# A change to a kernel

A Trainium2 kernel in raw Bass. Each change is traced through the code before it is run; then its result is given, and at the end why.

## The inputs

From the reference program:

~~~python
kernel_name = 'mk_cond_resid_d1_seqx_r2_45fdf4'
_drawn_inputs = setup_inputs
def setup_inputs(seed: int=0):
    np.random.seed(seed)
    _w = jnp.asarray
    def _rec_inputs():
        import jax
        import jax.numpy as jnp
        _rk = jax.random.key(seed)
        x = -0.000125 + 0.9999 * jax.random.normal(jax.random.fold_in(_rk, 1), (32, 512, 512), jnp.float32)
        _lenS = 512 - jax.random.randint(jax.random.fold_in(_rk, 7), (32,), 0, max(1, 512 // 4) + 1, jnp.int32)
        _lenS2 = 512 - jax.random.randint(jax.random.fold_in(_rk, 8), (32,), 0, max(1, 512 // 4) + 1, jnp.int32)
        cond_1024 = -0.00493535 + 1.00056 * jax.random.normal(jax.random.fold_in(_rk, 11), (32, 512), jnp.float32)
        return (x, cond_1024)
    x, cond_1024 = _rec_inputs()
    def _L0_cond_setup():
        import jax, jax.numpy as jnp
        import numpy as np
        import math
        N, T, D, H = (64, 256, 512, 512)
        key = jax.random.key(seed)
        k1, k2, k3, k4 = jax.random.split(key, 4)
        x = jax.random.normal(k1, (N, T, D), dtype=jnp.float32)
        h0 = jax.random.normal(k2, (N, H), dtype=jnp.float32)
        Wx = jax.random.normal(k3, (D, 4 * H), dtype=jnp.float32) / math.sqrt(D)
        Wh = jax.random.normal(k4, (H, 4 * H), dtype=jnp.float32) / math.sqrt(H)
        b = jnp.zeros((4 * H,), dtype=jnp.float32)
        return {'x': x, 'h0': h0, 'Wx': Wx, 'Wh': Wh, 'b': b}
    _L0_cond_all = _L0_cond_setup()
    _L0_cond_in = {k: v for k, v in _L0_cond_all.items() if k in ('Wx', 'Wh', 'b')}
    del _L0_cond_all
    return {'x': x, 'cond_1024': cond_1024, 'L0_cond_Wx': _L0_cond_in['Wx'], 'L0_cond_Wh': _L0_cond_in['Wh'], 'L0_cond_b': _L0_cond_in['b']}
def setup_inputs(seed=0):
    import zlib
    import numpy as np
    out = dict(_drawn_inputs(seed))
    spreads = {'L0_cond_b': (0.0, 0.1)}
    factors = {}
    for name, (base, spread) in spreads.items():
        noise = np.random.default_rng([zlib.crc32(name.encode()), seed]).standard_normal(out[name].shape)
        drawn = base * np.exp(spread * noise) if base else spread * noise
        out[name] = jnp.asarray(drawn.astype(out[name].dtype))
    for name, factor in factors.items():
        out[name] = (out[name] * factor).astype(out[name].dtype)
    return out
~~~

## The kernel

This version passes the check below.

~~~python
from contextlib import ExitStack
import concourse.bass as bass
from concourse import mybir
ALU = mybir.AluOpType
ACT = mybir.ActivationFunctionType
F32 = mybir.dt.float32
F16 = mybir.dt.float16
P = 128
GATES = 4
WSCALE = 64.0
CHUNK = 8
GROUP = 4
SLOTS = 4
def lstm_residual(nc, x, h0, w_x, w_h, bias, out):
    N, T, D = x.shape
    H = h0.shape[1]
    J = D // P
    assert D == H and J * N == P and w_x.shape[1] == GATES * H
    G = GATES * P
    RING = CHUNK * SLOTS
    CHUNKS = T // CHUNK
    assert T % CHUNK == 0 and CHUNK == 2 * GROUP and CHUNKS > SLOTS
    X_DMA = 16 * J
    UNSCALE = 1.0 / WSCALE
    x_v = [x[:, :, j * P:(j + 1) * P] for j in range(J)]
    out_v = [out[:, :, j * P:(j + 1) * P] for j in range(J)]
    w_v = [[w[j * P + k * N:j * P + (k + 1) * N, :] for j in range(J)] for w in (w_x, w_h) for k in range(J)]
    with ExitStack() as ctx:
        def sb(name, shape, dt):
            return ctx.enter_context(nc.sbuf_tensor(name, shape, dt))
        def psum(name, shape, dt):
            return ctx.enter_context(nc.psum_tensor(name, shape, dt))
        def sem(name):
            return ctx.enter_context(nc.semaphore(name))
        w_hi = sb("w_hi", [P, 2, J, J, G], F16)
        w_lo = sb("w_lo", [P, 2, J, J, G], F16)
        w_raw = sb("w_raw", [P, 2 * J, GATES * H], F32)
        bias_raw = sb("bias_raw", [P, G], F32)
        zeros = sb("zeros", [P, G], F16)
        x_ring = sb("x_ring", [P, RING * P], F32)
        h0_raw = sb("h0_raw", [P, P], F32)
        x_hi = sb("x_hi", [P, GROUP * P], F16)
        x_lo = sb("x_lo", [P, GROUP * P], F16)
        xT = sb("xT", [P, 2, 2, GROUP, P], F16)
        h_hi = sb("h_hi", [P, P], F16)
        h_lo = sb("h_lo", [P, P], F16)
        h_full = sb("h_full", [P, GROUP, P], F32)
        hT_hi = sb("hT_hi", [P, P], F16)
        hT_lo = sb("hT_lo", [P, P], F16)
        i_f = sb("i_f", [P, 2 * P], F32)
        g_gate = sb("g_gate", [P, P], F32)
        o_gate = sb("o_gate", [P, P], F32)
        c_state = sb("c_state", [P, P], F32)
        i_g = sb("i_g", [P, P], F32)
        f_c = sb("f_c", [P, P], F32)
        tanh_c = sb("tanh_c", [P, P], F32)
        gates = [psum(f"gates{p}", [P, G], F32) for p in range(2)]
        w_loaded = [sem(f"w_loaded{n}") for n in range(2 * J)]
        w_loaded_pool = [sem(f"w_loaded_pool{n}") for n in range(2 * J)]
        bias_loaded = sem("bias_loaded")
        h0_loaded = sem("h0_loaded")
        x_loaded = sem("x_loaded")
        out_stored = sem("out_stored")
        w_hi_ready = sem("w_hi_ready")
        w_lo_ready = sem("w_lo_ready")
        zeros_ready = sem("zeros_ready")
        banks_open = sem("banks_open")
        c_zeroed = sem("c_zeroed")
        x_hi_ready = sem("x_hi_ready")
        x_lo_ready = sem("x_lo_ready")
        xT_ready = sem("xT_ready")
        seeded = sem("seeded")
        gates_ready = sem("gates_ready")
        if_ready = sem("if_ready")
        g_ready = sem("g_ready")
        o_ready = sem("o_ready")
        i_g_ready = sem("i_g_ready")
        c_ready = sem("c_ready")
        tanh_c_ready = sem("tanh_c_ready")
        h_hi_ready = sem("h_hi_ready")
        h_full_ready = sem("h_full_ready")
        h_lo_ready = sem("h_lo_ready")
        hT_hi_ready = sem("hT_hi_ready")
        hT_lo_ready = sem("hT_lo_ready")
        out_ready = sem("out_ready")
        block = ctx.enter_context(nc.Block())
        def steps(engine, step, begin=0):
            with nc.Fori(begin, CHUNKS - 1, engines=(engine,), hint_back_edge=True) as c:
                for s in range(CHUNK):
                    step(c, s, CHUNK)
            for s in range(CHUNK):
                step(CHUNKS - 1, s, CHUNK - 1 - s)
        def ring_of(group):
            return bass.ds(group % (RING // GROUP) * (GROUP * P), GROUP * P)
        @block.sync
        def _(sp):
            def in_ring(j, slot, first=0, count=CHUNK):
                rows = x_ring[j * N:(j + 1) * N, bass.ds(slot * (CHUNK * P) + first * P, count * P)]
                return rows.rearrange("n (t f) -> n t f", f=P)
            def load_x(slot, t0):
                for j in range(J):
                    sp.dma_start(in_ring(j, slot), x_v[j][:, bass.ds(t0, CHUNK), :]).then_inc(x_loaded, 16)
            def store(slot, t0, first=0, count=CHUNK):
                for j in range(J):
                    sp.dma_start(out_v[j][:, bass.ds(t0 + first, count), :],
                                 in_ring(j, slot, first, count)).then_inc(out_stored, 16)
            def load_w(n):
                for j in range(J // 2):
                    sp.dma_start(w_raw[j * N:(j + 1) * N, n, :], w_v[n][j]).then_inc(w_loaded[n], 16)
            def chunk(c, loads=True):
                slot, t_out, t_in = c % SLOTS, c * CHUNK, (c + SLOTS) * CHUNK
                if not isinstance(c, int):
                    slot, t_out, t_in = sp.snap(slot), sp.snap(t_out), sp.snap(t_in)
                sp.wait_ge(out_ready, c * CHUNK + CHUNK)
                store(slot, t_out)
                if loads:
                    sp.wait_ge(x_loaded, (c + SLOTS) * X_DMA)
                    sp.wait_ge(out_stored, c * X_DMA + X_DMA)
                    load_x(slot, t_in)
            load_x(0, 0)
            for n in range(J):
                load_w(n)
            for j in range(J):
                src = bias.rearrange("(o g f) -> o g f", o=1, g=GATES)[:, :, j * P:(j + 1) * P]
                sp.dma_start(bias_raw[j * N:(j + 1) * N, :].rearrange("p (g f) -> p g f", g=GATES),
                             src.broadcast_to([N, GATES, P])).then_inc(bias_loaded, 16)
            for n in range(J, 2 * J):
                load_w(n)
            for c in range(1, SLOTS):
                sp.wait_ge(x_loaded, c * X_DMA)
                load_x(c, c * CHUNK)
            with sp.Fori(0, CHUNKS - SLOTS) as c:
                chunk(c)
            for c in range(CHUNKS - SLOTS, CHUNKS - 1):
                chunk(c, loads=False)
            for first in range(0, CHUNK, GROUP):
                sp.wait_ge(out_ready, T - CHUNK + first + GROUP)
                store((CHUNKS - 1) % SLOTS, T - CHUNK, first, GROUP)
            sp.wait_ge(out_stored, (CHUNKS + 1) * X_DMA)
        @block.gpsimd
        def _(pool):
            for n in range(2 * J):
                for j in range(J // 2, J):
                    pool.dma_start(w_raw[j * N:(j + 1) * N, n, :], w_v[n][j]).then_inc(w_loaded_pool[n], 16)
        @block.tensor
        def _(pe):
            def add(bank, stationary, w, which, k):
                for j in range(J):
                    mm = nc.tensor.matmul(gates[bank][j * N:(j + 1) * N, :], stationary, w[:, which, k, j, :],
                                          start=False, stop=False, skip_group_check=True)
                return mm
            def project(t, s):
                slot, r = (s // GROUP) % 2, s % GROUP
                for part, w in ((0, w_hi), (0, w_lo), (1, w_hi)):
                    for k in range(J):
                        add(s % 2, xT[:, slot, part, r, k * N:(k + 1) * N], w, 0, k)
            def first(hi, lo, which):
                for k in range(J):
                    rows = slice(k * N, (k + 1) * N)
                    pe.wait_ge(w_hi_ready, (which * J + k + 1) * J)
                    add(0, hi[:, rows], w_hi, which, k)
                    add(0, lo[:, rows], w_hi, which, k)
                    pe.wait_ge(w_lo_ready, (which * J + k + 1) * J)
                    mm = add(0, hi[:, rows], w_lo, which, k)
                return mm
            def recur(t, s):
                now = t + 1 if isinstance(t, int) else pe.snap(t + 1)
                pe.wait_ge(hT_hi_ready, now)
                for w in (w_hi, w_lo):
                    for k in range(J):
                        add(s % 2, hT_hi[:, k * N:(k + 1) * N], w, 1, k)
                pe.wait_ge(hT_lo_ready, now)
                for k in range(J):
                    mm = add(s % 2, hT_lo[:, k * N:(k + 1) * N], w_hi, 1, k)
                mm.then_inc(gates_ready, 1)
            def step(c, s, left):
                t = c * CHUNK + s
                recur(t, s)
                if left:
                    if (s + 1) % GROUP == 0:
                        pe.wait_ge(xT_ready, t + (1 + GROUP))
                    pe.wait_ge(seeded, t + 2)
                    project(t + 1, (s + 1) % CHUNK)
            pe.wait_ge(zeros_ready, 1)
            for p in range(2):
                mm = nc.tensor.matmul(gates[p][:, :], zeros[:, 0:P], zeros[:, :], start=True, stop=True)
            mm.then_inc(banks_open, 1)
            pe.wait_ge(seeded, 1)
            pe.wait_ge(xT_ready, GROUP)
            first(xT[:, 0, 0, 0, :], xT[:, 0, 1, 0, :], 0)
            pe.wait_ge(hT_hi_ready, 1)
            pe.wait_ge(hT_lo_ready, 1)
            first(hT_hi, hT_lo, 1).then_inc(gates_ready, 1)
            pe.wait_ge(seeded, 2)
            project(1, 1)
            for s in range(1, CHUNK):
                step(0, s, CHUNK)
            steps(mybir.EngineType.PE, step, begin=1)
        @block.scalar
        def _(act):
            def seed(t, s):
                nc.scalar.activation(gates[s % 2][:, :], bias_raw[:, :], ACT.Copy, scale=WSCALE).then_inc(seeded, 1)
            def cast_x(group):
                nc.scalar.activation(x_hi[:, :], x_ring[:, ring_of(group)], ACT.Copy).then_inc(x_hi_ready, GROUP)
            def step(c, s, left):
                t = c * CHUNK + s
                act.wait_ge(gates_ready, t + 1)
                bank = gates[s % 2]
                nc.scalar.activation(i_f[:, :], bank[:, 0:2 * P], ACT.Sigmoid,
                                     scale=UNSCALE).then_inc(if_ready, 1)
                nc.scalar.activation(g_gate[:, :], bank[:, 3 * P:4 * P], ACT.Tanh,
                                     scale=UNSCALE).then_inc(g_ready, 1)
                nc.scalar.activation(o_gate[:, :], bank[:, 2 * P:3 * P], ACT.Sigmoid,
                                     scale=UNSCALE).then_inc(o_ready, 1)
                act.wait_ge(c_ready, t + 1)
                nc.scalar.activation(tanh_c[:, :], c_state[:, :], ACT.Tanh).then_inc(tanh_c_ready, 1)
                if left >= 2:
                    act.wait_ge(o_ready, t + 1)
                    seed(t + 2, s + 2)
                if s % GROUP == 0 and left >= GROUP:
                    if (s + GROUP) % CHUNK == 0:
                        act.wait_ge(x_loaded, (t + (GROUP + CHUNK)) * (X_DMA // CHUNK))
                    cast_x(c * 2 + (s // GROUP + 1))
            def split_hi(n):
                act.wait_ge(w_loaded[n], 16 * (J // 2))
                act.wait_ge(w_loaded_pool[n], 16 * (J // 2))
                src = w_raw[:, n, :].rearrange("p (g j f) -> p j g f", g=GATES, j=J)
                dst = w_hi[:, n // J, n % J, :, :].rearrange("p j (g f) -> p j g f", g=GATES)
                for j in range(J):
                    nc.scalar.activation(dst[:, j, :, :], src[:, j, :, :], ACT.Copy,
                                         scale=WSCALE).then_inc(w_hi_ready, 1)
            act.dma_start(h0_raw[:, :], h0.rearrange("n (j f) -> j n f", j=J)).then_inc(h0_loaded, 16)
            act.preload_act_table_set("sigmoid_and_others")
            act.wait_ge(x_loaded, X_DMA)
            cast_x(0)
            for n in range(J):
                split_hi(n)
            act.wait_ge(bias_loaded, 16 * J)
            act.wait_ge(banks_open, 1)
            seed(0, 0)
            seed(1, 1)
            for n in range(J, 2 * J):
                split_hi(n)
            steps(mybir.EngineType.Activation, step)
        @block.vector
        def _(dve):
            def split_x(group):
                dve.wait_ge(x_hi_ready, group * GROUP + GROUP)
                nc.vector.tensor_tensor(x_lo[:, :], x_ring[:, ring_of(group)], x_hi[:, :],
                                        ALU.subtract).then_inc(x_lo_ready, GROUP)
            def transpose_x(part, slot):
                src = (x_hi, x_lo)[part]
                return nc.vector.transpose(xT[:, slot, part, :, :].rearrange("p r m -> p (r m)"), src[:, :])
            def transpose_h(ready, part, to, done, count):
                dve.wait_ge(ready, count)
                nc.vector.transpose(to[:, :], part[:, :]).then_inc(done, 1)
            def step(c, s, left):
                t, group = c * CHUNK + s, c * 2 + s // GROUP
                now = t + 1 if isinstance(t, int) else dve.snap(t + 1)
                h_now = h_full[:, s % GROUP, :]
                dve.wait_ge(if_ready, now)
                nc.vector.tensor_tensor(f_c[:, :], i_f[:, P:2 * P], c_state[:, :], ALU.mult)
                dve.wait_ge(g_ready, now)
                nc.vector.tensor_tensor(i_g[:, :], i_f[:, 0:P], g_gate[:, :], ALU.mult).then_inc(i_g_ready, 1)
                dve.wait_ge(i_g_ready, now)
                nc.vector.tensor_tensor(c_state[:, :], i_g[:, :], f_c[:, :], ALU.add).then_inc(c_ready, 1)
                dve.wait_ge(tanh_c_ready, now)
                if left:
                    nc.vector.tensor_tensor(h_hi[:, :], o_gate[:, :], tanh_c[:, :],
                                            ALU.mult).then_inc(h_hi_ready, 1)
                    transpose_h(h_hi_ready, h_hi, hT_hi, hT_hi_ready, t + 2)
                nc.vector.tensor_tensor(h_now, o_gate[:, :], tanh_c[:, :], ALU.mult).then_inc(h_full_ready, 1)
                dve.wait_ge(h_full_ready, now)
                if left:
                    nc.vector.tensor_tensor(h_lo[:, :], h_now, h_hi[:, :], ALU.subtract).then_inc(h_lo_ready, 1)
                    transpose_h(h_lo_ready, h_lo, hT_lo, hT_lo_ready, t + 2)
                r, slot = s % GROUP, (s // GROUP + 1) % 2
                if left >= GROUP - r:
                    if r == 0:
                        split_x(group + 1)
                    if r == 1:
                        transpose_x(0, slot)
                    if r == 2:
                        dve.wait_ge(x_lo_ready, t + (GROUP + GROUP - r))
                        transpose_x(1, slot).then_inc(xT_ready, GROUP)
                if r == GROUP - 1:
                    ring = x_ring[:, ring_of(group)]
                    nc.vector.tensor_tensor(ring, ring, h_full[:, :, :].rearrange("p r f -> p (r f)"),
                                            ALU.add).then_inc(out_ready, GROUP)
            def split_lo(n):
                src = w_raw[:, n, :].rearrange("p (g j f) -> p j g f", g=GATES, j=J)
                hi = w_hi[:, n // J, n % J, :, :].rearrange("p j (g f) -> p j g f", g=GATES)
                lo = w_lo[:, n // J, n % J, :, :].rearrange("p j (g f) -> p j g f", g=GATES)
                for j in range(J):
                    dve.wait_ge(w_hi_ready, n * J + j + 1)
                    nc.vector.scalar_tensor_tensor(out=lo[:, j, :, :], in0=src[:, j, :, :], scalar=WSCALE,
                                                   in1=hi[:, j, :, :], op0=ALU.mult,
                                                   op1=ALU.subtract).then_inc(w_lo_ready, 1)
            nc.vector.memset(zeros[:, :], 0.0).then_inc(zeros_ready, 1)
            nc.vector.memset(c_state[:, :], 0.0).then_inc(c_zeroed, 1)
            dve.wait_ge(h0_loaded, 16)
            nc.vector.tensor_copy(h_hi[:, :], h0_raw[:, :]).then_inc(h_hi_ready, 1)
            transpose_h(h_hi_ready, h_hi, hT_hi, hT_hi_ready, 1)
            nc.vector.tensor_tensor(h_lo[:, :], h0_raw[:, :], h_hi[:, :], ALU.subtract).then_inc(h_lo_ready, 1)
            transpose_h(h_lo_ready, h_lo, hT_lo, hT_lo_ready, 1)
            split_x(0)
            transpose_x(0, 0)
            dve.wait_ge(x_lo_ready, GROUP)
            transpose_x(1, 0).then_inc(xT_ready, GROUP)
            for n in range(2 * J):
                split_lo(n)
            dve.wait_ge(c_zeroed, 1)
            steps(mybir.EngineType.DVE, step)
_INS = ['x', 'cond_1024', 'L0_cond_Wx', 'L0_cond_Wh', 'L0_cond_b']
def kernel(**inputs):
    import numpy as _np
    import concourse.bacc as _bacc
    from concourse import mybir as _mybir
    from concourse.bass_utils import run_bass_kernel_spmd as _run
    nc = _bacc.Bacc("TRN2", target_bir_lowering=False, num_devices=1)
    arrays, args = {}, []
    for name in _INS:
        a = _np.ascontiguousarray(inputs[name])
        arrays[f"in_{name}_dram"] = a
        args.append(nc.dram_tensor(f"in_{name}_dram", a.shape, _mybir.dt.from_np(a.dtype), kind="ExternalInput").ap())
    o = nc.dram_tensor("out_0_dram", inputs['x'].shape, _mybir.dt.float32, kind="ExternalOutput").ap()
    lstm_residual(nc, *args, o)
    r = _run(nc, [arrays], core_ids=[0])
    return r.results[0]["out_0_dram"]
~~~

## The check

Each version is built for the chip and then run in the instruction-level simulator with its race detector on. The run must end, and the outputs must be finite and agree with the reference within bounds. A version can fail by a data race, a semaphore race, a deadlock, NaN or inf, wrong values, a read of memory that it has not written, or a refusal by the build. The simulator fills memory that was never written with NaN and refuses most reads of bytes that still belong to an earlier tile.

## Change 1, to the kernel above

~~~diff
--- before.py
+++ after.py
@@ -11,15 +11,22 @@
 CHUNK = 8
 GROUP = 4
 SLOTS = 4
+BODY = 4
+P_A11, P_S1, P_S2, P_A12, P_S3, P_S4, P_A22 = range(7)
+EARLY, LATE = slice(0, 3), slice(3, 7)
+A11, S1, S2, A21, A12, S3, S4, A22 = range(8)
+F_EARLY, F_LATE = slice(0, 3), slice(4, 8)
 def lstm_residual(nc, x, h0, w_x, w_h, bias, out):
     N, T, D = x.shape
     H = h0.shape[1]
     J = D // P
     assert D == H and J * N == P and w_x.shape[1] == GATES * H
     G = GATES * P
+    HALF = G // 2
+    B = P // 2
     RING = CHUNK * SLOTS
     CHUNKS = T // CHUNK
-    assert T % CHUNK == 0 and CHUNK == 2 * GROUP and CHUNKS > SLOTS
+    assert T % CHUNK == 0 and CHUNK == 2 * GROUP and CHUNKS > SLOTS and GROUP == 4 and BODY == 4
     X_DMA = 16 * J
     UNSCALE = 1.0 / WSCALE
     x_v = [x[:, :, j * P:(j + 1) * P] for j in range(J)]
@@ -32,16 +39,21 @@
             return ctx.enter_context(nc.psum_tensor(name, shape, dt))
         def sem(name):
             return ctx.enter_context(nc.semaphore(name))
-        w_hi = sb("w_hi", [P, 2, J, J, G], F16)
-        w_lo = sb("w_lo", [P, 2, J, J, G], F16)
+        xw_hi = sb("xw_hi", [P, 7, 2, J, HALF], F16)
+        xw_lo = sb("xw_lo", [P, 7, 2, J, HALF], F16)
+        hw_hi = sb("hw_hi", [P, J, J, G], F16)
+        hw_lo = sb("hw_lo", [P, J, J, G], F16)
         w_raw = sb("w_raw", [P, 2 * J, GATES * H], F32)
         bias_raw = sb("bias_raw", [P, G], F32)
+        bias_diff = sb("bias_diff", [P, HALF], F32)
         zeros = sb("zeros", [P, G], F16)
         x_ring = sb("x_ring", [P, RING * P], F32)
         h0_raw = sb("h0_raw", [P, P], F32)
-        x_hi = sb("x_hi", [P, GROUP * P], F16)
-        x_lo = sb("x_lo", [P, GROUP * P], F16)
-        xT = sb("xT", [P, 2, 2, GROUP, P], F16)
+        x_now = sb("x_now", [P, GROUP * P], F32)
+        x_blocks = sb("x_blocks", [P, 2, 2, 8, B], F32)
+        xT_hi = sb("xT_hi", [P, 2, 7, B], F16)
+        xT_lo = sb("xT_lo", [P, 2, 7, B], F16)
+        s1t1 = sb("s1t1", [P, HALF], F32)
         h_hi = sb("h_hi", [P, P], F16)
         h_lo = sb("h_lo", [P, P], F16)
         h_full = sb("h_full", [P, GROUP, P], F32)
@@ -54,23 +66,44 @@
         i_g = sb("i_g", [P, P], F32)
         f_c = sb("f_c", [P, P], F32)
         tanh_c = sb("tanh_c", [P, P], F32)
-        gates = [psum(f"gates{p}", [P, G], F32) for p in range(2)]
+        if_even = [psum(f"if_even{p}", [P, G], F32) for p in range(2)]
+        if_odd = [psum(f"if_odd{p}", [P, G], F32) for p in range(2)]
+        og_even = psum("og_even", [P, G], F32)
+        og_odd = psum("og_odd", [P, G], F32)
+        s1t1_sum = psum("s1t1_sum", [P, G], F32)
         w_loaded = [sem(f"w_loaded{n}") for n in range(2 * J)]
         w_loaded_pool = [sem(f"w_loaded_pool{n}") for n in range(2 * J)]
         bias_loaded = sem("bias_loaded")
         h0_loaded = sem("h0_loaded")
         x_loaded = sem("x_loaded")
         out_stored = sem("out_stored")
-        w_hi_ready = sem("w_hi_ready")
-        w_lo_ready = sem("w_lo_ready")
+        w_diff_ready = sem("w_diff_ready")
+        xw_hi_ready = [sem(f"xw_hi_ready{n}") for n in range(7)]
+        xw_lo_ready = [sem(f"xw_lo_ready{n}") for n in range(7)]
+        hw_hi_ready = sem("hw_hi_ready")
+        hw_lo_ready = sem("hw_lo_ready")
+        bias_diff_ready = sem("bias_diff_ready")
         zeros_ready = sem("zeros_ready")
         banks_open = sem("banks_open")
         c_zeroed = sem("c_zeroed")
-        x_hi_ready = sem("x_hi_ready")
-        x_lo_ready = sem("x_lo_ready")
-        xT_ready = sem("xT_ready")
+        x_now_ready = sem("x_now_ready")
+        x_blocks_ready = sem("x_blocks_ready")
+        early_hi_ready = sem("early_hi_ready")
+        early_ready = sem("early_ready")
+        late_hi_ready = sem("late_hi_ready")
+        late_ready = sem("late_ready")
+        a11_done = sem("a11_done")
+        s1_done = sem("s1_done")
+        s2_done = sem("s2_done")
+        s3_done = sem("s3_done")
+        a22_done = sem("a22_done")
         seeded = sem("seeded")
-        gates_ready = sem("gates_ready")
+        if_even_ready = sem("if_even_ready")
+        s1t1_ready = sem("s1t1_ready")
+        og_even_ready = sem("og_even_ready")
+        og_odd_ready = sem("og_odd_ready")
+        if_gates_ready = sem("if_gates_ready")
+        og_gates_ready = sem("og_gates_ready")
         if_ready = sem("if_ready")
         g_ready = sem("g_ready")
         o_ready = sem("o_ready")
@@ -84,12 +117,12 @@
         hT_lo_ready = sem("hT_lo_ready")
         out_ready = sem("out_ready")
         block = ctx.enter_context(nc.Block())
-        def steps(engine, step, begin=0):
-            with nc.Fori(begin, CHUNKS - 1, engines=(engine,), hint_back_edge=True) as c:
-                for s in range(CHUNK):
-                    step(c, s, CHUNK)
-            for s in range(CHUNK):
-                step(CHUNKS - 1, s, CHUNK - 1 - s)
+        def steps(engine, step, body=CHUNK, begin=0):
+            with nc.Fori(begin, T // body - 1, engines=(engine,), hint_back_edge=True) as c:
+                for s in range(body):
+                    step(c * body + s, s, body, c)
+            for s in range(body):
+                step(T - body + s, s, body - 1 - s, T // body - 1)
         def ring_of(group):
             return bass.ds(group % (RING // GROUP) * (GROUP * P), GROUP * P)
         @block.sync
@@ -104,9 +137,6 @@
                 for j in range(J):
                     sp.dma_start(out_v[j][:, bass.ds(t0 + first, count), :],
                                  in_ring(j, slot, first, count)).then_inc(out_stored, 16)
-            def load_w(n):
-                for j in range(J // 2):
-                    sp.dma_start(w_raw[j * N:(j + 1) * N, n, :], w_v[n][j]).then_inc(w_loaded[n], 16)
             def chunk(c, loads=True):
                 slot, t_out, t_in = c % SLOTS, c * CHUNK, (c + SLOTS) * CHUNK
                 if not isinstance(c, int):
@@ -118,14 +148,9 @@
                     sp.wait_ge(out_stored, c * X_DMA + X_DMA)
                     load_x(slot, t_in)
             load_x(0, 0)
-            for n in range(J):
-                load_w(n)
-            for j in range(J):
-                src = bias.rearrange("(o g f) -> o g f", o=1, g=GATES)[:, :, j * P:(j + 1) * P]
-                sp.dma_start(bias_raw[j * N:(j + 1) * N, :].rearrange("p (g f) -> p g f", g=GATES),
-                             src.broadcast_to([N, GATES, P])).then_inc(bias_loaded, 16)
-            for n in range(J, 2 * J):
-                load_w(n)
+            for n in range(2 * J):
+                for j in range(J // 2):
+                    sp.dma_start(w_raw[j * N:(j + 1) * N, n, :], w_v[n][j]).then_inc(w_loaded[n], 16)
             for c in range(1, SLOTS):
                 sp.wait_ge(x_loaded, c * X_DMA)
                 load_x(c, c * CHUNK)
@@ -144,118 +169,241 @@
                     pool.dma_start(w_raw[j * N:(j + 1) * N, n, :], w_v[n][j]).then_inc(w_loaded_pool[n], 16)
         @block.tensor
         def _(pe):
-            def add(bank, stationary, w, which, k):
+            def product(bank, n, pair, first=0, last=6, start=False):
+                for g in range(first, last):
+                    part, k = divmod(g, 2)
+                    x_part, w_part = ((xT_hi, xw_hi), (xT_hi, xw_lo), (xT_lo, xw_hi))[part]
+                    for j in range(J):
+                        mm = nc.tensor.matmul(bank[j * N:(j + 1) * N, 0:HALF], x_part[:, pair, n, k * N:(k + 1) * N],
+                                              w_part[:, n, k, j, :], start=start and g == 0, stop=False,
+                                              skip_group_check=True)
+                return mm
+            def recur_add(bank, half, hT, w, k):
                 for j in range(J):
-                    mm = nc.tensor.matmul(gates[bank][j * N:(j + 1) * N, :], stationary, w[:, which, k, j, :],
+                    mm = nc.tensor.matmul(bank[j * N:(j + 1) * N, 0:HALF], hT[:, k * N:(k + 1) * N],
+                                          w[:, k, j, half * HALF:(half + 1) * HALF],
                                           start=False, stop=False, skip_group_check=True)
                 return mm
-            def project(t, s):
-                slot, r = (s // GROUP) % 2, s % GROUP
-                for part, w in ((0, w_hi), (0, w_lo), (1, w_hi)):
+            def recur(t, s, weights=False):
+                now = t + 1 if isinstance(t, int) else pe.snap(t + 1)
+                banks = (if_odd[s // 2 % 2], og_odd) if s % 2 else (if_even[s // 2 % 2], og_even)
+                pe.wait_ge(hT_hi_ready, now)
+                if weights:
+                    pe.wait_ge(hw_lo_ready, J)
+                for half in range(2):
+                    for w in (hw_hi, hw_lo):
+                        for k in range(J):
+                            recur_add(banks[half], half, hT_hi, w, k)
+                    if not half:
+                        pe.wait_ge(hT_lo_ready, now)
                     for k in range(J):
-                        add(s % 2, xT[:, slot, part, r, k * N:(k + 1) * N], w, 0, k)
-            def first(hi, lo, which):
-                for k in range(J):
-                    rows = slice(k * N, (k + 1) * N)
-                    pe.wait_ge(w_hi_ready, (which * J + k + 1) * J)
-                    add(0, hi[:, rows], w_hi, which, k)
-                    add(0, lo[:, rows], w_hi, which, k)
-                    pe.wait_ge(w_lo_ready, (which * J + k + 1) * J)
-                    mm = add(0, hi[:, rows], w_lo, which, k)
-                return mm
-            def recur(t, s):
-                now = t + 1 if isinstance(t, int) else pe.snap(t + 1)
-                pe.wait_ge(hT_hi_ready, now)
-                for w in (w_hi, w_lo):
-                    for k in range(J):
-                        add(s % 2, hT_hi[:, k * N:(k + 1) * N], w, 1, k)
-                pe.wait_ge(hT_lo_ready, now)
-                for k in range(J):
-                    mm = add(s % 2, hT_lo[:, k * N:(k + 1) * N], w_hi, 1, k)
-                mm.then_inc(gates_ready, 1)
-            def step(c, s, left):
-                t = c * CHUNK + s
-                recur(t, s)
-                if left:
-                    if (s + 1) % GROUP == 0:
-                        pe.wait_ge(xT_ready, t + (1 + GROUP))
-                    pe.wait_ge(seeded, t + 2)
-                    project(t + 1, (s + 1) % CHUNK)
+                        mm = recur_add(banks[half], half, hT_lo, hw_hi, k)
+                    mm.then_inc((if_gates_ready, og_gates_ready)[half], 1)
+            def open_pair(q, p):
+                pe.wait_ge(seeded, q + 1)
+                pe.wait_ge(early_ready, q + 1)
+                product(if_odd[p], P_A11, p).then_inc(a11_done, 1)
+            def middle(q, p, weights=False):
+                if weights:
+                    pe.wait_ge(xw_lo_ready[P_S1], 1)
+                else:
+                    pe.wait_ge(s1t1_ready, q)
+                product(s1t1_sum, P_S1, p, start=True).then_inc(s1_done, 1)
+                if weights:
+                    pe.wait_ge(xw_lo_ready[P_S2], 1)
+                pe.wait_ge(if_even_ready, q + 1)
+                product(if_odd[p], P_S2, p).then_inc(s2_done, 1)
+                if weights:
+                    pe.wait_ge(xw_lo_ready[P_A12], 1)
+                pe.wait_ge(late_ready, q + 1)
+                product(if_even[p], P_A12, p, last=3)
+            def close_even(q, p, weights=False):
+                if weights:
+                    pe.wait_ge(xw_lo_ready[P_S3], 1)
+                pe.wait_ge(og_even_ready, q + 1)
+                product(if_odd[p], P_S3, p).then_inc(s3_done, 1)
+                product(if_even[p], P_A12, p, first=3)
+                if weights:
+                    pe.wait_ge(xw_lo_ready[P_S4], 1)
+                product(og_even, P_S4, p)
+            def close_odd(q, p, weights=False):
+                if weights:
+                    pe.wait_ge(xw_lo_ready[P_A22], 1)
+                pe.wait_ge(og_odd_ready, q + 1)
+                product(if_odd[p], P_A22, p).then_inc(a22_done, 1)
+            def step(t, s, left, c):
+                q, p = c * (BODY // 2) + s // 2, s // 2 % 2
+                recur(t, s, weights=isinstance(t, int) and t == 0)
+                if s % 2 == 0:
+                    if left >= 3:
+                        middle(q + 1, 1 - p)
+                    close_odd(q, p, weights=isinstance(t, int) and t == 0)
+                else:
+                    if left >= 2:
+                        close_even(q + 1, 1 - p)
+                    if left >= 4:
+                        open_pair(q + 2, p)
             pe.wait_ge(zeros_ready, 1)
-            for p in range(2):
-                mm = nc.tensor.matmul(gates[p][:, :], zeros[:, 0:P], zeros[:, :], start=True, stop=True)
+            for bank in (*if_even, *if_odd, og_even, og_odd):
+                mm = nc.tensor.matmul(bank[:, :], zeros[:, 0:P], zeros[:, :], start=True, stop=True)
             mm.then_inc(banks_open, 1)
-            pe.wait_ge(seeded, 1)
-            pe.wait_ge(xT_ready, GROUP)
-            first(xT[:, 0, 0, 0, :], xT[:, 0, 1, 0, :], 0)
-            pe.wait_ge(hT_hi_ready, 1)
-            pe.wait_ge(hT_lo_ready, 1)
-            first(hT_hi, hT_lo, 1).then_inc(gates_ready, 1)
-            pe.wait_ge(seeded, 2)
-            project(1, 1)
-            for s in range(1, CHUNK):
-                step(0, s, CHUNK)
-            steps(mybir.EngineType.PE, step, begin=1)
+            pe.wait_ge(xw_lo_ready[P_A11], 1)
+            open_pair(0, 0)
+            middle(0, 0, weights=True)
+            close_even(0, 0, weights=True)
+            open_pair(1, 1)
+            for s in range(BODY):
+                step(s, s, BODY, 0)
+            steps(mybir.EngineType.PE, step, BODY, begin=1)
         @block.scalar
         def _(act):
-            def seed(t, s):
-                nc.scalar.activation(gates[s % 2][:, :], bias_raw[:, :], ACT.Copy, scale=WSCALE).then_inc(seeded, 1)
-            def cast_x(group):
-                nc.scalar.activation(x_hi[:, :], x_ring[:, ring_of(group)], ACT.Copy).then_inc(x_hi_ready, GROUP)
-            def step(c, s, left):
-                t = c * CHUNK + s
-                act.wait_ge(gates_ready, t + 1)
-                bank = gates[s % 2]
-                nc.scalar.activation(i_f[:, :], bank[:, 0:2 * P], ACT.Sigmoid,
+            def seed(p):
+                nc.scalar.activation(if_odd[p][:, 0:HALF], bias_raw[:, 0:HALF], ACT.Copy,
+                                     scale=WSCALE).then_inc(seeded, 1)
+            def copy_even(q, p):
+                act.wait_ge(a11_done, q + 1)
+                nc.scalar.activation(if_even[p][:, 0:HALF], if_odd[p][:, 0:HALF], ACT.Copy).then_inc(if_even_ready, 1)
+            def copy_x(group):
+                nc.scalar.activation(x_now[:, :], x_ring[:, ring_of(group)], ACT.Copy).then_inc(x_now_ready, 1)
+            def cast_early(group, pair):
+                act.wait_ge(x_blocks_ready, group * 6 + 6)
+                nc.scalar.activation(xT_hi[:, pair % 2, EARLY, :], x_blocks[:, pair // 2 % 2, pair % 2, F_EARLY, :],
+                                     ACT.Copy).then_inc(early_hi_ready, 1)
+            def cast_late(group, pair):
+                act.wait_ge(x_blocks_ready, group * 6 + 6)
+                nc.scalar.activation(xT_hi[:, pair % 2, LATE, :], x_blocks[:, pair // 2 % 2, pair % 2, F_LATE, :],
+                                     ACT.Copy).then_inc(late_hi_ready, 1)
+            def step(t, s, left, c):
+                q, r = c * (CHUNK // 2) + s // 2, s // 2
+                i_f_bank, og_bank = (if_odd[r % 2], og_odd) if s % 2 else (if_even[r % 2], og_even)
+                act.wait_ge(if_gates_ready, t + 1)
+                nc.scalar.activation(i_f[:, :], i_f_bank[:, 0:2 * P], ACT.Sigmoid,
                                      scale=UNSCALE).then_inc(if_ready, 1)
-                nc.scalar.activation(g_gate[:, :], bank[:, 3 * P:4 * P], ACT.Tanh,
+                act.wait_ge(og_gates_ready, t + 1)
+                nc.scalar.activation(g_gate[:, :], og_bank[:, P:2 * P], ACT.Tanh,
                                      scale=UNSCALE).then_inc(g_ready, 1)
-                nc.scalar.activation(o_gate[:, :], bank[:, 2 * P:3 * P], ACT.Sigmoid,
+                nc.scalar.activation(o_gate[:, :], og_bank[:, 0:P], ACT.Sigmoid,
                                      scale=UNSCALE).then_inc(o_ready, 1)
+                if s % 2 and left >= 4:
+                    act.wait_ge(if_ready, t + 1)
+                    seed(r % 2)
                 act.wait_ge(c_ready, t + 1)
                 nc.scalar.activation(tanh_c[:, :], c_state[:, :], ACT.Tanh).then_inc(tanh_c_ready, 1)
-                if left >= 2:
-                    act.wait_ge(o_ready, t + 1)
-                    seed(t + 2, s + 2)
-                if s % GROUP == 0 and left >= GROUP:
-                    if (s + GROUP) % CHUNK == 0:
-                        act.wait_ge(x_loaded, (t + (GROUP + CHUNK)) * (X_DMA // CHUNK))
-                    cast_x(c * 2 + (s // GROUP + 1))
-            def split_hi(n):
+                if s % 2:
+                    if left >= 4:
+                        copy_even(q + 2, r % 2)
+                    if left >= 6:
+                        cast_early(c * 2 + (s + 5) // GROUP, r + 3)
+                if s % GROUP == 0 and left >= CHUNK:
+                    if s == 0:
+                        act.wait_ge(x_loaded, (c + 2) * X_DMA)
+                    act.wait_ge(x_blocks_ready, (c * 2 + s // GROUP) * 6 + 12)
+                    copy_x(c * 2 + s // GROUP + 2)
+                if s % 2 == 0 and left >= 5:
+                    act.wait_ge(a22_done, q + 1)
+                    cast_late(c * 2 + (s + 4) // GROUP, r + 2)
+            def split_hi(src, dst):
+                return nc.scalar.activation(dst, src, ACT.Copy, scale=WSCALE)
+            def split_x_hi(n, k0, gates):
+                for k in range(2):
+                    a = split_hi(w_raw[:, k0 + k, gates * HALF * J:(gates + 1) * HALF * J]
+                                 .rearrange("p (g j f) -> p g j f", g=2, j=J),
+                                 xw_hi[:, n, k, :, :].rearrange("p j (g f) -> p g j f", g=2))
+                a.then_inc(xw_hi_ready[n], 1)
+            def split_h_hi(k):
+                src = w_raw[:, J + k, :].rearrange("p (g j f) -> p j g f", g=GATES, j=J)
+                dst = hw_hi[:, k, :, :].rearrange("p j (g f) -> p j g f", g=GATES)
+                for j in range(J):
+                    a = split_hi(src[:, j, :, :], dst[:, j, :, :])
+                a.then_inc(hw_hi_ready, 1)
+            act.dma_start(h0_raw[:, :], h0.rearrange("n (j f) -> j n f", j=J)).then_inc(h0_loaded, 16)
+            for j in range(J):
+                src = bias.rearrange("(o g f) -> o g f", o=1, g=GATES)[:, :, j * P:(j + 1) * P]
+                act.dma_start(bias_raw[j * N:(j + 1) * N, :].rearrange("p (g f) -> p g f", g=GATES),
+                              src.broadcast_to([N, GATES, P])).then_inc(bias_loaded, 16)
+            act.preload_act_table_set("sigmoid_and_others")
+            act.wait_ge(x_loaded, X_DMA)
+            copy_x(0)
+            act.wait_ge(x_blocks_ready, 2)
+            copy_x(1)
+            for pair in range(2):
+                cast_early(0, pair)
+                cast_late(0, pair)
+            act.wait_ge(bias_loaded, 16 * J)
+            act.wait_ge(banks_open, 1)
+            seed(0)
+            seed(1)
+            for n in range(2):
                 act.wait_ge(w_loaded[n], 16 * (J // 2))
                 act.wait_ge(w_loaded_pool[n], 16 * (J // 2))
-                src = w_raw[:, n, :].rearrange("p (g j f) -> p j g f", g=GATES, j=J)
-                dst = w_hi[:, n // J, n % J, :, :].rearrange("p j (g f) -> p j g f", g=GATES)
-                for j in range(J):
-                    nc.scalar.activation(dst[:, j, :, :], src[:, j, :, :], ACT.Copy,
-                                         scale=WSCALE).then_inc(w_hi_ready, 1)
-            act.dma_start(h0_raw[:, :], h0.rearrange("n (j f) -> j n f", j=J)).then_inc(h0_loaded, 16)
-            act.preload_act_table_set("sigmoid_and_others")
-            act.wait_ge(x_loaded, X_DMA)
-            cast_x(0)
-            for n in range(J):
-                split_hi(n)
-            act.wait_ge(bias_loaded, 16 * J)
-            act.wait_ge(banks_open, 1)
-            seed(0, 0)
-            seed(1, 1)
-            for n in range(J, 2 * J):
-                split_hi(n)
+            split_x_hi(P_A11, 0, 0)
+            act.wait_ge(w_diff_ready, 1)
+            split_x_hi(P_S1, 0, 1)
+            for n in range(2, J):
+                act.wait_ge(w_loaded[n], 16 * (J // 2))
+                act.wait_ge(w_loaded_pool[n], 16 * (J // 2))
+            split_x_hi(P_A12, 2, 0)
+            split_x_hi(P_S4, 2, 1)
+            copy_even(0, 0)
+            act.wait_ge(w_diff_ready, 2)
+            split_x_hi(P_S2, 0, 1)
+            act.wait_ge(w_diff_ready, 3)
+            split_x_hi(P_A22, 2, 0)
+            act.wait_ge(w_diff_ready, 4)
+            split_x_hi(P_S3, 0, 1)
+            for k in range(J):
+                act.wait_ge(w_loaded[J + k], 16 * (J // 2))
+                act.wait_ge(w_loaded_pool[J + k], 16 * (J // 2))
+                split_h_hi(k)
+            copy_even(1, 1)
+            act.wait_ge(s2_done, 1)
+            cast_early(1, 2)
             steps(mybir.EngineType.Activation, step)
         @block.vector
         def _(dve):
-            def split_x(group):
-                dve.wait_ge(x_hi_ready, group * GROUP + GROUP)
-                nc.vector.tensor_tensor(x_lo[:, :], x_ring[:, ring_of(group)], x_hi[:, :],
-                                        ALU.subtract).then_inc(x_lo_ready, GROUP)
-            def transpose_x(part, slot):
-                src = (x_hi, x_lo)[part]
-                return nc.vector.transpose(xT[:, slot, part, :, :].rearrange("p r m -> p (r m)"), src[:, :])
             def transpose_h(ready, part, to, done, count):
                 dve.wait_ge(ready, count)
                 nc.vector.transpose(to[:, :], part[:, :]).then_inc(done, 1)
-            def step(c, s, left):
-                t, group = c * CHUNK + s, c * 2 + s // GROUP
+            def transpose_x(group, g, odd):
+                dve.wait_ge(x_now_ready, group + 1)
+                src = x_now[:, :].rearrange("p (q s h f) -> p q s h f", q=2, s=2, h=2)
+                first = (A11, A21)[odd]
+                dst = x_blocks[:, g % 2, :, first:first + 5:4, :]
+                nc.vector.transpose(dst, src[:, :, odd, :, :]).then_inc(x_blocks_ready, 1)
+            def combine(group, g, to, a, b, op, after):
+                blocks = x_blocks[:, g % 2, :, :, :]
+                dve.wait_ge(x_blocks_ready, group * 6 + after)
+                nc.vector.tensor_tensor(blocks[:, :, to, :], blocks[:, :, a, :], blocks[:, :, b, :],
+                                        op).then_inc(x_blocks_ready, 1)
+            def combine_first(group, g):
+                combine(group, g, S1, A21, A22, ALU.add, 2)
+                combine(group, g, S3, A11, A21, ALU.subtract, 2)
+            def combine_rest(group, g):
+                combine(group, g, S2, S1, A11, ALU.subtract, 3)
+                combine(group, g, S4, A12, S2, ALU.subtract, 5)
+            def rest_early(q, pair):
+                dve.wait_ge(early_hi_ready, q + 1)
+                nc.vector.tensor_tensor(xT_lo[:, pair % 2, EARLY, :], x_blocks[:, pair // 2 % 2, pair % 2, F_EARLY, :],
+                                        xT_hi[:, pair % 2, EARLY, :], ALU.subtract).then_inc(early_ready, 1)
+            def rest_late(q, pair):
+                dve.wait_ge(late_hi_ready, q + 1)
+                nc.vector.tensor_tensor(xT_lo[:, pair % 2, LATE, :], x_blocks[:, pair // 2 % 2, pair % 2, F_LATE, :],
+                                        xT_hi[:, pair % 2, LATE, :], ALU.subtract).then_inc(late_ready, 1)
+            def take_s1t1(q):
+                dve.wait_ge(s1_done, q + 1)
+                nc.vector.tensor_tensor(s1t1[:, :], s1t1_sum[:, 0:HALF], bias_diff[:, :],
+                                        ALU.add).then_inc(s1t1_ready, 1)
+            def fill_og_even(q, p):
+                dve.wait_ge(s2_done, q + 1)
+                dve.wait_ge(s1t1_ready, q + 1)
+                nc.vector.tensor_tensor(og_even[:, 0:HALF], if_odd[p][:, 0:HALF], s1t1[:, :],
+                                        ALU.add).then_inc(og_even_ready, 1)
+            def fill_og_odd(q, p):
+                dve.wait_ge(s3_done, q + 1)
+                nc.vector.tensor_tensor(og_odd[:, 0:HALF], if_odd[p][:, 0:HALF], s1t1[:, :],
+                                        ALU.add).then_inc(og_odd_ready, 1)
+            def step(t, s, left, c):
+                q, r, group = c * (CHUNK // 2) + s // 2, s // 2, c * 2 + s // GROUP
                 now = t + 1 if isinstance(t, int) else dve.snap(t + 1)
                 h_now = h_full[:, s % GROUP, :]
                 dve.wait_ge(if_ready, now)
@@ -264,6 +412,11 @@
                 nc.vector.tensor_tensor(i_g[:, :], i_f[:, 0:P], g_gate[:, :], ALU.mult).then_inc(i_g_ready, 1)
                 dve.wait_ge(i_g_ready, now)
                 nc.vector.tensor_tensor(c_state[:, :], i_g[:, :], f_c[:, :], ALU.add).then_inc(c_ready, 1)
+                if s % 2 == 0 and left >= 3:
+                    take_s1t1(q + 1)
+                if s % 2 and left >= 2:
+                    dve.wait_ge(o_ready, now)
+                    fill_og_odd(q + 1, (r + 1) % 2)
                 dve.wait_ge(tanh_c_ready, now)
                 if left:
                     nc.vector.tensor_tensor(h_hi[:, :], o_gate[:, :], tanh_c[:, :],
@@ -274,28 +427,52 @@
                 if left:
                     nc.vector.tensor_tensor(h_lo[:, :], h_now, h_hi[:, :], ALU.subtract).then_inc(h_lo_ready, 1)
                     transpose_h(h_lo_ready, h_lo, hT_lo, hT_lo_ready, t + 2)
-                r, slot = s % GROUP, (s // GROUP + 1) % 2
-                if left >= GROUP - r:
-                    if r == 0:
-                        split_x(group + 1)
-                    if r == 1:
-                        transpose_x(0, slot)
-                    if r == 2:
-                        dve.wait_ge(x_lo_ready, t + (GROUP + GROUP - r))
-                        transpose_x(1, slot).then_inc(xT_ready, GROUP)
-                if r == GROUP - 1:
+                if s % 2 == 0:
+                    if left >= 3:
+                        fill_og_even(q + 1, (r + 1) % 2)
+                    if left >= 5:
+                        rest_late(q + 2, r + 2)
+                elif left >= 6:
+                    rest_early(q + 3, r + 3)
+                if left >= CHUNK:
+                    ahead, g = group + 2, s // GROUP
+                    if s % GROUP == 0:
+                        transpose_x(ahead, g, 0)
+                    if s % GROUP == 1:
+                        transpose_x(ahead, g, 1)
+                        combine_first(ahead, g)
+                    if s % GROUP == 2:
+                        combine_rest(ahead, g)
+                if s % GROUP == GROUP - 1:
                     ring = x_ring[:, ring_of(group)]
                     nc.vector.tensor_tensor(ring, ring, h_full[:, :, :].rearrange("p r f -> p (r f)"),
                                             ALU.add).then_inc(out_ready, GROUP)
-            def split_lo(n):
-                src = w_raw[:, n, :].rearrange("p (g j f) -> p j g f", g=GATES, j=J)
-                hi = w_hi[:, n // J, n % J, :, :].rearrange("p j (g f) -> p j g f", g=GATES)
-                lo = w_lo[:, n // J, n % J, :, :].rearrange("p j (g f) -> p j g f", g=GATES)
+            def split_lo(src, hi, lo):
+                return nc.vector.scalar_tensor_tensor(out=lo, in0=src, scalar=WSCALE, in1=hi,
+                                                      op0=ALU.mult, op1=ALU.subtract)
+            def split_x_lo(n, k0, gates):
+                dve.wait_ge(xw_hi_ready[n], 1)
+                for k in range(2):
+                    src = w_raw[:, k0 + k, :].rearrange("p (g j f) -> p g j f", g=GATES, j=J)
+                    hi = xw_hi[:, n, k, :, :].rearrange("p j (g f) -> p g j f", g=2)
+                    lo = xw_lo[:, n, k, :, :].rearrange("p j (g f) -> p g j f", g=2)
+                    for g in range(2):
+                        v = split_lo(src[:, 2 * gates + g, :, :], hi[:, g, :, :], lo[:, g, :, :])
+                v.then_inc(xw_lo_ready[n], 1)
+            def split_h_lo(k):
+                dve.wait_ge(hw_hi_ready, k + 1)
+                src = w_raw[:, J + k, :].rearrange("p (g j f) -> p j g f", g=GATES, j=J)
+                hi = hw_hi[:, k, :, :].rearrange("p j (g f) -> p j g f", g=GATES)
+                lo = hw_lo[:, k, :, :].rearrange("p j (g f) -> p j g f", g=GATES)
                 for j in range(J):
-                    dve.wait_ge(w_hi_ready, n * J + j + 1)
-                    nc.vector.scalar_tensor_tensor(out=lo[:, j, :, :], in0=src[:, j, :, :], scalar=WSCALE,
-                                                   in1=hi[:, j, :, :], op0=ALU.mult,
-                                                   op1=ALU.subtract).then_inc(w_lo_ready, 1)
+                    v = split_lo(src[:, j, :, :], hi[:, j, :, :], lo[:, j, :, :])
+                v.then_inc(hw_lo_ready, 1)
+            def raw(k0, gates):
+                return w_raw[:, k0:k0 + 2, gates * HALF * J:(gates + 1) * HALF * J]
+            def difference(to, a, b, after):
+                if after is not None:
+                    dve.wait_ge(xw_lo_ready[after], 1)
+                nc.vector.tensor_tensor(to, a, b, ALU.subtract).then_inc(w_diff_ready, 1)
             nc.vector.memset(zeros[:, :], 0.0).then_inc(zeros_ready, 1)
             nc.vector.memset(c_state[:, :], 0.0).then_inc(c_zeroed, 1)
             dve.wait_ge(h0_loaded, 16)
@@ -303,12 +480,47 @@
             transpose_h(h_hi_ready, h_hi, hT_hi, hT_hi_ready, 1)
             nc.vector.tensor_tensor(h_lo[:, :], h0_raw[:, :], h_hi[:, :], ALU.subtract).then_inc(h_lo_ready, 1)
             transpose_h(h_lo_ready, h_lo, hT_lo, hT_lo_ready, 1)
-            split_x(0)
-            transpose_x(0, 0)
-            dve.wait_ge(x_lo_ready, GROUP)
-            transpose_x(1, 0).then_inc(xT_ready, GROUP)
-            for n in range(2 * J):
-                split_lo(n)
+            for group in range(2):
+                transpose_x(group, group, 0)
+                transpose_x(group, group, 1)
+                combine_first(group, group)
+                combine_rest(group, group)
+            for pair in range(2):
+                rest_early(pair, pair)
+                rest_late(pair, pair)
+            dve.wait_ge(bias_loaded, 16 * J)
+            nc.vector.tensor_tensor(bias_diff[:, :], bias_raw[:, HALF:G], bias_raw[:, 0:HALF],
+                                    ALU.subtract).then_inc(bias_diff_ready, 1)
+            dve.wait_ge(bias_diff_ready, 1)
+            nc.vector.tensor_scalar(out=bias_diff[:, :], in0=bias_diff[:, :], scalar1=WSCALE, scalar2=None,
+                                    op0=ALU.mult).then_inc(bias_diff_ready, 1)
+            for n in range(2):
+                dve.wait_ge(w_loaded[n], 16 * (J // 2))
+                dve.wait_ge(w_loaded_pool[n], 16 * (J // 2))
+            difference(raw(0, 1), raw(0, 1), raw(0, 0), None)
+            split_x_lo(P_A11, 0, 0)
+            split_x_lo(P_S1, 0, 1)
+            for n in range(2, J):
+                dve.wait_ge(w_loaded[n], 16 * (J // 2))
+                dve.wait_ge(w_loaded_pool[n], 16 * (J // 2))
+            difference(raw(0, 1), raw(2, 1), raw(0, 1), P_S1)
+            split_x_lo(P_A12, 2, 0)
+            split_x_lo(P_S4, 2, 1)
+            split_x_lo(P_S2, 0, 1)
+            difference(raw(2, 0), raw(2, 0), raw(0, 1), P_A12)
+            dve.wait_ge(w_diff_ready, 3)
+            difference(raw(0, 1), raw(0, 1), raw(0, 0), P_S2)
+            dve.wait_ge(bias_diff_ready, 2)
+            take_s1t1(0)
+            split_x_lo(P_A22, 2, 0)
+            split_x_lo(P_S3, 0, 1)
+            fill_og_even(0, 0)
+            for k in range(J // 2):
+                split_h_lo(k)
+            fill_og_odd(0, 0)
+            for k in range(J // 2, J):
+                split_h_lo(k)
+            rest_early(2, 2)
             dve.wait_ge(c_zeroed, 1)
             steps(mybir.EngineType.DVE, step)
 _INS = ['x', 'cond_1024', 'L0_cond_Wx', 'L0_cond_Wh', 'L0_cond_b']
~~~

### Trace

1. The diff, hunk by hunk.
 - Constants: `BODY = 4`, product names 0 to 6, block names 0 to 7, and the slices EARLY/LATE and F_EARLY/F_LATE. HALF = 256, B = 64.
 - Buffers: `w_hi/w_lo` become `xw_*` [P,7,2,J,256] and `hw_*`. New are `bias_diff`, `x_now`, `x_blocks`, `xT_hi/lo`, `s1t1`.
 - PSUM: `gates` becomes seven banks. Semaphores are split per stage.
 - `steps` takes a body length and passes `t, s, left, c`.
 - SP: the bias loads move to the ACT queue.
 - PE: `product`, `recur`, `open_pair`, `middle`, `close_even`, `close_odd`.
 - ACT: `seed`, `copy_even`, `copy_x`, `cast_*`, and a new weight split.
 - DVE: transposes in fp32, block sums, `rest_*`, `take_s1t1`, `fill_og_*`, and weight differences in place in `w_raw`.

2. Space, in bytes per partition.
 - Weights: xw 2×28672 = 57344; hw 2×16384 = 32768; w_raw 65536; sum 155648.
 - bias_raw 2048, bias_diff 1024, zeros 1024, x_ring 16384, h0_raw 512, x_now 2048, x_blocks 8192, xT 3584, s1t1 1024. Running total 191488.
 - h and gate tensors: 256+256+2048+512+1024+6×512 = 7168. Total 198656.
 - The Trainium skill gives about 208 KiB usable, which is 212992. It fits. Seven PSUM banks of eight also fit.

3. Is the algebra right? Blocks: S1=A21+A22, S2=S1−A11, S3=A11−A21, S4=A12−S2.
 - Weights, in order: `raw(0,1)` becomes T1=B12−B11, then B22−T1=T2. `raw(2,0)` becomes B21−T2. `raw(0,1)` becomes T2−B11=B22−B12.
 - if_even = bias + A11·B11 + A12·B21, which is right.
 - if_odd = bias + A11·B11 + S2·T2 + S3·T3 + A22·(B21−T2), the Winograd form.
 - `s1t1` carries S1·T1 plus 64·(b_og−b_if). og_even adds S4·B22. og_odd takes if_odd after S3 and before A22, plus s1t1.
 - Gate order is i,f | o,g: `og_bank[:, 0:P]` is o and `P:2*P` is g. The values agree.

4. Indices. `transpose_x` writes `first:first+5:4`: 0,4 (A11,A12) or 3,7 (A21,A22). EARLY 0..2 takes F 0..2. LATE products 3..6 (A12,S3,S4,A22) take F 4..7. Source and destination of the transpose are both [P,2,2,64] fp32, whole 32×32 blocks. The skill describes the Vector transpose as 32×32 blocks; it does not say how a multi-dim fp32 pattern is accepted, which leaves a small doubt.

5. PSUM bits. The zero matmuls with `start=True` open six whole banks, so bits stay set and ACT/DVE seeds are added to; the skill says those engines leave bits alone. `s1t1_sum` is not opened: its product has `start=start and g == 0`, once for each j, and each j is its own quadrant. So each clear reaches only its own 32 partitions. `take_s1t1` reads only `0:HALF`, all written. `fill_og_*` has one PSUM input and an fp32 output, legal.

6. In-place `w_raw`. ACT's S1 split waits `w_diff_ready` 1. The second difference waits `xw_lo_ready[P_S1]`, which follows ACT's read through `xw_hi_ready`. The third waits A12's lo; the fourth waits S2's lo and `w_diff_ready` 3. DVE's own re-reads (S1, S2, A22, S3 lo) each wait an `xw_hi_ready` that follows the difference, so the stale same-engine read is closed.

7. Prelude for a cycle.
 - `copy_x(1)` waits `x_blocks_ready` 2, the two transposes of group 0.
 - PE open_pair(0) needs A11 lo and seeded 1; `copy_even(0,0)` needs a11_done 1; S2 needs if_even_ready 1; fill_og_even(0) needs s2_done 1; close_even(0) needs og_even_ready 1; fill_og_odd(0) needs s3_done 1.
 - DVE has issued the S1, S2, A12, S4 and S3 lo splits before the fills that depend on them, and ACT's splits wait for weight loads and earlier differences. `copy_even(1,1)` waits a11_done 2, after close_even(0). No cycle closes.

8. Steady trip, pair q, p = q%2.
 - PE even: recur, middle(q+1), close_odd(q). middle waits s1t1_ready q+1 (the previous read of s1t1_sum) and if_even_ready q+2, late_ready q+2, all from pair q−1.
 - DVE even: take_s1t1(q+1) waits s1_done q+2; fill_og_even(q+1) waits s2_done q+2, after the `tanh_c_ready` wait.
 - PE odd: recur, close_even(q+1) waits og_even_ready q+2, open_pair(q+2) waits seeded q+3.
 - ACT odd: `seed` precedes c_ready, and copy_even(q+2) follows a11_done q+3. DVE odd: fill_og_odd(q+1) waits s3_done q+2. None waits on something behind itself.

9. Does `fill_og_even` collide with ACT's read of og_even? DVE has passed `tanh_c_ready` t+1, and ACT, strict FIFO, issued the o read before a tanh that itself waited c_ready. `fill_og_odd` runs before tanh, so the added `dve.wait_ge(o_ready, now)` is what closes it. The seed on if_odd[p] follows the odd recur and the sigmoid's `if_ready`; PE meanwhile works on 1−p and og_even until seeded.

10. Is `xT_hi` overwritten early? `cast_early` for q+3 takes the slot of q+1 with no s2_done wait in the loop. ACT has passed if_gates_ready 2q+2, set by the odd recur, which PE issues after middle(q+1); matmuls complete in order by the skill. That covers S1 and S2. A11 is earlier. `cast_late` for q+2 waits a22_done q+1, the last use of pair q. The xT_lo writes follow the hi semaphores.

11. x_blocks and x_now. DVE at s%4==0 of group g writes group g+2 in the same parity; the last readers are cast_late/rest_late of pair 2g+1, at s%4==2 of group g−1, already waited. `copy_x` of base+2 waits base·6+12, all six steps of base+1. Chunk c+1 is awaited with x_loaded (c+2)·64. Combine waits 2,2,3,5 match counts 3,4,5,6.

12. Ends. PE's last loop c=126 opens 254 and 255; the tail has left 3,2,1,0, giving middle(255), close_even(255), no open. ACT tail left 7..0: seeds and copies at s=1,3 (254, 255), cast_early(255) at s=1, cast_late 254, 255 at s=0, 2. DVE has the same thresholds. Loop c=62 copies groups 126 and 127, the last. Counts match.

13. Other reads. hT_hi is rewritten only after g_ready, hence after both halves of recur. i_f is rewritten after if_gates_ready, which needs hT_lo_ready. Weights for h: recur(0) waits hw_lo_ready 4.

14. No fault was found. The riskiest access is the unguarded `cast_early` into the live pair slot, closed by `act.wait_ge(if_gates_ready, t + 1)`. What doubt is left lies in the strided fp32 transpose. The forecast is a pass.

Verdict before the run: it passes the check (chance of passing: 85 in 100).

### Result

The version passed the check. It also gave the right result on a Trainium2 chip.

## Why change 1 passed

A near version failed with a data race:

~~~text
RaceCondition: Single-core race (core 0)
WRITE(w_raw) without proper synchronization with prior op READ(w_raw) which is DVE instruction #30, but this WRITE is only synchronized with DVE instructions through #25.
Prior Instruction I-2885 : DVE TensorScalarPtr wait:S[xw_hi_ready1]>=1 out=[dt.float16@xw_lo_set+2048:[[14336, 128], [256, 4], [1, 128]]] in=[dt.float32@w_raw_set+1024:[[16384, 128], [1, 512]], 64, dt.float16@xw_hi_set+2048:[[14336, 128], [256, 4], [1, 128]]] op0=AluOpType.mult reverse0=False op1=AluOpType.subtract reverse1=False apply_transpose=False is_tensor_scalar_addr=False is_scalar_tensor_tensor=True is_tensor_tensor_scan=False negate_second_output=False 
[cut]
~~~

From that version to this one:

~~~diff
--- before.py
+++ after.py
@@ -470,5 +470,7 @@
             def raw(k0, gates):
                 return w_raw[:, k0:k0 + 2, gates * HALF * J:(gates + 1) * HALF * J]
-            def difference(to, a, b):
+            def difference(to, a, b, after):
+                if after is not None:
+                    dve.wait_ge(xw_lo_ready[after], 1)
                 nc.vector.tensor_tensor(to, a, b, ALU.subtract).then_inc(w_diff_ready, 1)
             nc.vector.memset(zeros[:, :], 0.0).then_inc(zeros_ready, 1)
@@ -496,5 +498,5 @@
                 dve.wait_ge(w_loaded[n], 16 * (J // 2))
                 dve.wait_ge(w_loaded_pool[n], 16 * (J // 2))
-            difference(raw(0, 1), raw(0, 1), raw(0, 0))
+            difference(raw(0, 1), raw(0, 1), raw(0, 0), None)
             split_x_lo(P_A11, 0, 0)
             split_x_lo(P_S1, 0, 1)
@@ -502,10 +504,11 @@
                 dve.wait_ge(w_loaded[n], 16 * (J // 2))
                 dve.wait_ge(w_loaded_pool[n], 16 * (J // 2))
-            difference(raw(0, 1), raw(2, 1), raw(0, 1))
+            difference(raw(0, 1), raw(2, 1), raw(0, 1), P_S1)
             split_x_lo(P_A12, 2, 0)
             split_x_lo(P_S4, 2, 1)
             split_x_lo(P_S2, 0, 1)
-            difference(raw(2, 0), raw(2, 0), raw(0, 1))
-            difference(raw(0, 1), raw(0, 1), raw(0, 0))
+            difference(raw(2, 0), raw(2, 0), raw(0, 1), P_A12)
+            dve.wait_ge(w_diff_ready, 3)
+            difference(raw(0, 1), raw(0, 1), raw(0, 0), P_S2)
             dve.wait_ge(bias_diff_ready, 2)
             take_s1t1(0)
~~~

The fault of the near version lies in the setup, where `difference` overwrites quarters of the Wx rows of `w_raw` in place and earlier splits may still be reading them. The parent kernel never wrote `w_raw` after its loads.

The near version shows this. Its printed read is DVE #30: it waits `xw_hi_ready1`, writes `xw_lo` at 2048 and reads `w_raw` at 1024. That is the first operation of `split_x_lo(P_S1, 0, 1)` (product 1; gate 2 starts at 2·512 = 1024). The write is not printed. It is likely `difference(raw(0, 1), raw(2, 1), raw(0, 1))`, the next write to that range, synchronized only through #25.

This version passes `P_S1`, so `dve.wait_ge(xw_lo_ready[after], 1)` runs first; that semaphore rises on the split's last operation. The third difference waits `P_A12`; the fourth waits `P_S2` and `w_diff_ready` 3, because the third reads `raw(0, 1)`. ACT's reads are covered too: each lo split waits `xw_hi_ready`.

The deciding rule comes from the message: DVE order alone does not order a write after an earlier DVE read. The Trainium skill measures only the read-after-write case, so harm on a chip from the near version is not shown.

The trace in hindsight. The forecast was right. Step 6 decided it: it names the `xw_lo_ready[P_S1]` wait, the A12 and S2 waits and `w_diff_ready` 3, the lines that differ from the near version. The recounted totals hold: 198656 bytes, pairs 254 and 255 opened at c=126, groups 126 and 127 copied at c=62. Step 14 ranked `cast_early` as the riskiest access, while the near version's run shows the `w_raw` overwrite broke. Step 4's doubt about the strided fp32 transpose is settled by the simulator pass and the right result on a Trainium2 chip.

To carry over. When a change starts rewriting a loaded buffer in place, list every earlier reader of those bytes, including those on the writing engine itself, and find for each a completion wait before the write.
